# A change to a kernel

A Trainium2 kernel in Tile for eight cores. Each change is traced through the code before it is run; then its result is given, and at the end why.

## The reference

~~~python
import numpy as np
import jax
import jax.numpy as jnp
def _softmax(x, axis=-1):
    return jax.nn.softmax(x, axis=axis)
def _gelu(x):
    return jax.nn.gelu(x, approximate=True)
def _silu(x):
    return jax.nn.silu(x)
def _sigmoid(x):
    return jax.nn.sigmoid(x)
def _layernorm(x, axis=-1, eps=1e-05):
    m = jnp.mean(x, axis=axis, keepdims=True)
    v = jnp.var(x, axis=axis, keepdims=True)
    return (x - m) / jnp.sqrt(v + eps)
def _scatter_add(tgt, idx, src, axis=0):
    return tgt.at[idx].add(src)
def _segment_sum(src, seg, n):
    return jax.ops.segment_sum(src, seg, n)
kernel_name = 'mk_recurrent_d1_jaxref_r8_1de646'
def setup_float32(seed: int=0):
    np.random.seed(seed)
    _w = jnp.asarray
    def _L0_attn_setup():
        import jax, jax.numpy as jnp
        import numpy as np
        import math
        B, S, D, H = (4, 256, 128, 16)
        DK = D // H
        key = jax.random.key(0)
        ks = jax.random.split(key, 5)
        scale = 1.0 / math.sqrt(D)
        return {'x': jax.random.normal(ks[0], (B, S, D), dtype=jnp.float32), 'Wv': jax.random.normal(ks[1], (D, D), dtype=jnp.float32) * scale, 'bv': jax.random.normal(ks[2], (D,), dtype=jnp.float32) * scale, 'Wo': jax.random.normal(ks[3], (D, D), dtype=jnp.float32) * scale, 'bo': jax.random.normal(ks[4], (D,), dtype=jnp.float32) * scale}
    _L0_attn_in = _L0_attn_setup()
    def _L0_ffn_setup():
        import jax, jax.numpy as jnp
        import numpy as np
        E = 8
        TOP_K = 2
        LN_EPS = 1e-05
        def _layernorm(x, g, b):
            mu = jnp.mean(x, axis=-1, keepdims=True)
            var = jnp.var(x, axis=-1, keepdims=True)
            return (x - mu) * jax.lax.rsqrt(var + LN_EPS) * g + b
        key = jax.random.key(0)
        ks = jax.random.split(key, 4)
        B, T, H, HF = (4, 256, 128, 256)
        s_in = 1.0 / np.sqrt(H)
        s_hid = 1.0 / np.sqrt(HF)
        return {'x': jax.random.normal(ks[0], (B, T, H), dtype=jnp.float32), 'ln_g': jnp.ones((H,), dtype=jnp.float32), 'ln_b': jnp.zeros((H,), dtype=jnp.float32), 'rW': jax.random.normal(ks[1], (H, E), dtype=jnp.float32) * s_in, 'rb': jnp.zeros((E,), dtype=jnp.float32), 'W1': jax.random.normal(ks[2], (E, H, HF), dtype=jnp.float32) * s_in, 'b1': jnp.zeros((E, HF), dtype=jnp.float32), 'W2': jax.random.normal(ks[3], (E, HF, H), dtype=jnp.float32) * s_hid, 'b2': jnp.zeros((E, H), dtype=jnp.float32)}
    _L0_ffn_in = _L0_ffn_setup()
    _d = {'L0_attn_x': _L0_attn_in['x'], 'L0_attn_Wv': _L0_attn_in['Wv'], 'L0_attn_bv': _L0_attn_in['bv'], 'L0_attn_Wo': _L0_attn_in['Wo'], 'L0_attn_bo': _L0_attn_in['bo'], 'L0_ffn_ln_g': _L0_ffn_in['ln_g'], 'L0_ffn_ln_b': _L0_ffn_in['ln_b'], 'L0_ffn_rW': _L0_ffn_in['rW'], 'L0_ffn_rb': _L0_ffn_in['rb'], 'L0_ffn_W1': _L0_ffn_in['W1'], 'L0_ffn_b1': _L0_ffn_in['b1'], 'L0_ffn_W2': _L0_ffn_in['W2'], 'L0_ffn_b2': _L0_ffn_in['b2']}
    _x0 = _d['L0_attn_x']
    _d['L0_attn_x'] = jax.random.normal(jax.random.fold_in(jax.random.key(0), 1), (4, 1024, 128), dtype=_x0.dtype)
    del _x0
    return _d
def reference_float32(L0_attn_x, L0_attn_Wv, L0_attn_bv, L0_attn_Wo, L0_attn_bo, L0_ffn_ln_g, L0_ffn_ln_b, L0_ffn_rW, L0_ffn_rb, L0_ffn_W1, L0_ffn_b1, L0_ffn_W2, L0_ffn_b2):
    def _L0_attn_ref(x, Wv, bv, Wo, bo):
        import jax, jax.numpy as jnp
        import numpy as np
        import math
        B, S, D, H = (4, 256, 128, 16)
        DK = D // H
        b, s, d = x.shape
        h, dk = (H, DK)
        p = jnp.einsum('bsd,ed->bse', x, Wv) + bv
        p = p.reshape(b, s, h, dk).transpose(0, 2, 1, 3)
        q = k = v = p
        scores = jnp.einsum('bhqd,bhkd->bhqk', q, k) / math.sqrt(dk)
        attn = jax.nn.softmax(scores, axis=-1)
        out = jnp.einsum('bhqk,bhkd->bhqd', attn, v)
        out = out.reshape(b, s, h * dk)
        return jnp.einsum('bsd,ed->bse', out, Wo) + bo
    def _L0_ffn_ref(x, ln_g, ln_b, rW, rb, W1, b1, W2, b2):
        import jax, jax.numpy as jnp
        import numpy as np
        E = 8
        TOP_K = 2
        LN_EPS = 1e-05
        def _layernorm(x, g, b):
            mu = jnp.mean(x, axis=-1, keepdims=True)
            var = jnp.var(x, axis=-1, keepdims=True)
            return (x - mu) * jax.lax.rsqrt(var + LN_EPS) * g + b
        z = _layernorm(x, ln_g, ln_b)
        logits = jnp.einsum('bth,he->bte', z, rW) + rb
        probs = jax.nn.softmax(logits, axis=-1)
        topv, topi = jax.lax.top_k(probs, TOP_K)
        mask = jnp.sum(jax.nn.one_hot(topi, E, dtype=probs.dtype) * topv[..., None], axis=-2)
        denom = jnp.maximum(jnp.sum(mask, axis=-1, keepdims=True), 1e-08)
        w = mask / denom
        hid = jax.nn.gelu(jnp.einsum('bth,ehf->btef', z, W1) + b1, approximate=False)
        outs = jnp.einsum('btef,efh->bteh', hid, W2) + b2
        mixed = jnp.sum(outs * w[..., None], axis=2)
        return x + mixed
    x = L0_attn_x
    xn = _layernorm(x, axis=-1)
    s = _L0_attn_ref(xn, L0_attn_Wv, L0_attn_bv, L0_attn_Wo, L0_attn_bo)
    g = _silu(_L0_ffn_ref(xn, L0_ffn_ln_g, L0_ffn_ln_b, L0_ffn_rW, L0_ffn_rb, L0_ffn_W1, L0_ffn_b1, L0_ffn_W2, L0_ffn_b2))
    x = x + s * g
    return x
_drawn_inputs = setup_float32
def setup_float32(seed=0):
    import zlib
    import numpy as np
    out = dict(_drawn_inputs(seed))
    spreads = {'L0_ffn_ln_g': (1.0, 0.2),
     'L0_ffn_ln_b': (0.0, 0.1),
     'L0_ffn_rb': (0.0, 0.1),
     'L0_ffn_b1': (0.0, 0.292),
     'L0_ffn_b2': (0.0, 0.1)}
    factors = {}
    for name, (base, spread) in spreads.items():
        noise = np.random.default_rng([zlib.crc32(name.encode()), seed]).standard_normal(out[name].shape)
        drawn = base * np.exp(spread * noise) if base else spread * noise
        out[name] = jnp.asarray(drawn.astype(out[name].dtype))
    for name, factor in factors.items():
        out[name] = (out[name] * factor).astype(out[name].dtype)
    return out
def setup_inputs():
    return {k: jnp.asarray(v).astype(jnp.bfloat16) for k, v in setup_float32(0).items()}
def reference(**inputs):
    out = reference_float32(**{k: v.astype(jnp.float32) for k, v in inputs.items()})
    return jax.tree.map(lambda v: v.astype(jnp.bfloat16), out)
~~~

## The kernel

This version passes the check below.

~~~python
import contextlib
import math
import concourse.bass as bass
from concourse import masks, mybir
from concourse.libnrt import (
    PhysicalAddress,
    get_dma_mask_from_physical,
    logical_to_physical_core_id,
)
from concourse.kernels.custom_comms.operand import DstId, remote_transfer
BF = mybir.dt.bfloat16
F32 = mybir.dt.float32
U32 = mybir.dt.uint32
AF = mybir.ActivationFunctionType
ALU = mybir.AluOpType
AX = mybir.AxisListType
ENG = mybir.EngineType
NODE = 128
EPS = 1e-5
SCALE = 1.0 / math.sqrt(8.0)
SHIFT = 40.0
SAFE = 110.0
_LO = [[(0, 0, 4)], [(1, 1, 3), (3, 3, 1)]]
_HI = [[(0, 4, 4)], [(1, 4, 4)], [(2, 4, 4)], [(3, 4, 4)]]
_MID = [[(2, 2, 2), (6, 6, 2)]]
_END = [[(4, 4, 4)], [(5, 5, 3), (7, 7, 1)]]
ORDER = [_LO + _HI + _MID + _END, _LO[:1] + _HI + _LO[1:] + _END + _MID]
NSTEP = 9
SLOTS = [(1, 0), (2, 0), (3, 0), (4, 0), (5, 0), (6, 0), (7, 0), (5, 1), (6, 1), (7, 1)]
NROWS = [1, 4, 4, 4, 4, 4, 4, 1, 4, 4]
def input_shard_spec():
    return {
        "L0_attn_x": (("core_a", "core_b"), None, None),
        "L0_attn_Wv": ("hbm", None),
        "L0_attn_bv": ("hbm",),
    }
def _phys(logical, parity):
    return logical_to_physical_core_id(logical, parity, trn_type="TRN2")
def _same_map():
    return all(_phys(c, 0) == _phys(c, 1) for c in range(NODE))
def _mask(ps, pd, n, taken=0):
    free = get_dma_mask_from_physical(ps, pd) & ~taken
    mine = [e for e in range(16) if free >> e & 1][:n]
    assert len(mine) == n
    return sum(1 << e for e in mine)
def _send(arm, rank, src, dst, sem, n, taken=0):
    lg = arm.logical % NODE
    pd = _phys(lg - lg % 8 + rank, arm.node_id_4 & 1)
    mask = _mask(arm.pa.phys, pd, n, taken)
    pa = PhysicalAddress.from_phys(pd)
    return (
        remote_transfer(
            dst_ids=[DstId(rid=pa.rid, pnc=pa.pnc)],
            dma_engine_mask=mask,
            remote_sem=sem,
            src=src,
            dst=dst,
        ),
        mask,
    )
def kernel(tc, ins, outs):
    nc = tc.nc
    out = outs[0]
    arms_n = NODE if _same_map() else 4 * NODE
    x = ins["L0_attn_x"]
    W1, W2 = ins["L0_ffn_W1"], ins["L0_ffn_W2"]
    Wo = ins["L0_attn_Wo"]
    with (
        tc.sbuf_pool(name="sb", bufs=1) as sb,
        tc.sbuf_pool(name="eb", bufs=16) as eb,
        tc.sbuf_pool(name="hb", bufs=6) as hbp,
        tc.psum_pool(name="ps", bufs=3) as ps,
        tc.psum_pool(name="pa", bufs=1) as pacc,
        tc.manual_schedule(engines={ENG.PE, ENG.Activation, ENG.DVE, ENG.Pool, ENG.SP}),
    ):
        V, G, A, P = nc.vector, nc.gpsimd, nc.scalar, nc.tensor
        def S(dtype=F32):
            return ps.tile([128, 1024 if dtype == F32 else 2048], dtype, tag="S", name="S")
        def bankA(shape, dtype=F32):
            return pacc.tile(shape, dtype, tag="A", name="bA")
        def bankB(shape, dtype=F32):
            return pacc.tile(shape, dtype, tag="B", name="bB")
        x_sb = sb.tile([128, 8, 128], BF, name="x_sb")
        for g, eng in ((0, nc.sync), (1, A)):
            eng.dma_start(
                out=x_sb[:, 4 * g : 4 * g + 4, :],
                in_=x[0, 512 * g : 512 * g + 512, :].rearrange("(p t) d -> p t d", t=4),
            )
        wv_sb = sb.tile([64, 128], BF, name="wv_sb")
        nc.sync.dma_start(out=wv_sb[:], in_=ins["L0_attn_Wv"][:, :])
        epsb = sb.tile([128, 1], F32, name="epsb")
        rows = sb.tile([32, 128], BF, name="rows")
        V.memset(rows[:], 0.0)
        V.memset(epsb[:], EPS)
        warm = sb.tile([128, 1], F32, name="warm")
        bv = ins["L0_attn_bv"]
        for q in range(2):
            A.dma_start(
                out=rows[q : q + 1, :].rearrange("o (j c) -> o j c", j=4)[:, :, 0:8],
                in_=bv[32 * q : 32 * q + 32].rearrange("(o j k) -> o j k", o=1, j=4),
            )
        A.activation(warm[:], epsb[:], AF.Sqrt)
        nc.sync.dma_start(out=rows[2:18, :], in_=ins["L0_ffn_b1"][:, :].rearrange("e (u f) -> (e u) f", u=2))
        nc.sync.dma_start(out=rows[18:19, :], in_=ins["L0_ffn_ln_g"][:].rearrange("(o d) -> o d", o=1))
        nc.sync.dma_start(out=rows[19:20, :], in_=ins["L0_ffn_ln_b"][:].rearrange("(o d) -> o d", o=1))
        bvb = sb.tile([128, 64], BF, name="bvb")
        nc.sync.dma_start(out=bvb[:], in_=bv[:].partition_broadcast(128))
        wo_sb = sb.tile([128, 128], BF, name="wo_sb")
        rw_sb = sb.tile([128, 8], BF, name="rw_sb")
        rbb = sb.tile([128, 8], BF, name="rbb")
        bob = sb.tile([128, 128], BF, name="bob")
        b2_sb = sb.tile([8, 128], BF, name="b2_sb")
        w1_sb = sb.tile([128, 8, 256], BF, name="w1_sb")
        w2_sb = sb.tile([128, 8, 2, 128], BF, name="w2_sb")
        nc.sync.dma_start(out=rw_sb[:], in_=ins["L0_ffn_rW"][:, :])
        nc.sync.dma_start(out=rbb[:], in_=ins["L0_ffn_rb"][:].partition_broadcast(128))
        nc.sync.dma_start(out=wo_sb[:], in_=Wo[:, :])
        nc.sync.dma_start(out=bob[:], in_=ins["L0_attn_bo"][:].partition_broadcast(128))
        nc.sync.dma_start(out=b2_sb[:], in_=ins["L0_ffn_b2"][:, :])
        ident = sb.tile([128, 128], BF, name="ident")
        masks.make_identity(nc, ident[:])
        wvp = sb.tile([128, 2, 4, 32], BF, name="wvp")
        V.memset(wvp[:], 0.0)
        zero = sb.tile([128, 288], BF, name="zero")
        V.memset(zero[:], 0.0)
        eps2 = sb.tile([128, 1], F32, name="eps2")
        V.memset(eps2[:], EPS * EPS)
        wsel = sb.tile([128, 4, 224], BF, name="wsel")
        V.memset(wsel[:], 0.0)
        vaug = sb.tile([128, 8, 8, 9], BF, name="vaug")
        V.memset(vaug[:], 1.0)
        pid = G.partition_id()
        own0 = (pid % 2) * 4
        vbd_t = sb.tile([128, 28 * 4 * 72], BF, name="vbd")
        G.memset(vbd_t[:].bitcast(U32), 0)
        vbd = vbd_t[:].rearrange("p (a b j h k) -> p a b j h k", a=4, b=4, h=8, k=9)
        identf = sb.tile([128, 128], F32, name="identf")
        Ts, Tp = [], []
        for pr in range(4):
            T_t = sb.tile([128, 2 * 40 * 128], BF, name=f"T{pr}")
            Ts.append(T_t[:].rearrange("p (h s n e) -> p h s e n", h=2, n=128, e=2))
            Tp.append(T_t[:].bitcast(U32).rearrange("p (h s i c) -> p h s i c", h=2, i=4, c=32))
        def clear(pr):
            for s0 in (2, 16):
                G.memset(Tp[pr][:, :, s0 : s0 + 4, 2:4, :], 0)
        st = sb.tile([128, 8, 6], F32, name="st")
        mv = sb.tile([128, 8, 2], F32, name="mv")
        sd = sb.tile([128, 8, 2], F32, name="sd")
        mr = sb.tile([128, 8, 2], F32, name="mr")
        xn = sb.tile([128, 8, 128], BF, name="xn")
        xT = sb.tile([128, 1024], BF, name="xT")
        cols = sb.tile([128, 32], F32, name="cols")
        wvT = sb.tile([128, 64], BF, name="wvT")
        def bn(lo, hi):
            for i in range(lo, hi):
                V.bn_stats(st[:, i, :], x_sb[:, i, :])
        def aggr(lo, hi):
            for i in range(lo, hi):
                V.bn_aggr(mv[:, i, :], st[:, i, :])
            A.activation(sd[:, lo:hi, 0:1], mv[:, lo:hi, 1:2], AF.Sqrt, bias=epsb[:])
            A.activation(sd[:, lo:hi, 1:2], mv[:, lo:hi, 1:2], AF.Sqrt, scale=1.0 + EPS, bias=eps2[:])
        def norm(eng, i):
            eng.tensor_scalar(
                xn[:, i, :], x_sb[:, i, :], mv[:, i, 0:1], mr[:, i, 0:1], op0=ALU.subtract, op1=ALU.mult
            )
        pt = S(BF)
        pw = bankB([128, 96], BF)
        P.transpose(pw[:, 0:64], wv_sb[:], ident[0:64, 0:64])
        A.copy(wvp[:, :, :, 0:8], pw[:, 0:64].rearrange("p (q j k) -> p q j k", q=2, j=4))
        bn(0, 4)
        aggr(0, 4)
        A.copy(wvT[:], pw[:, 0:64])
        P.transpose(pw[:, 64:96], rows[:], ident[0:32, 0:32])
        A.copy(cols[:], pw[:, 64:96])
        bn(4, 8)
        V.reciprocal(mr[:, 0:4, 0:1], sd[:, 0:4, 0:1])
        aggr(4, 8)
        A.activation(warm[:], sd[:, 7, 0:1], AF.Exp, scale=0.0)
        for i, eng in enumerate((V, V, V, G)):
            norm(eng, i)
        for i in range(4):
            P.transpose(pt[:, 128 * i : 128 * i + 128], xn[:, i, :], ident[:])
        V.tensor_copy(xT[:, 0:512], pt[:, 0:512])
        V.reciprocal(mr[:, 4:8, 0:1], sd[:, 4:8, 0:1])
        V.reciprocal(mr[:, :, 1:2], sd[:, :, 1:2])
        norm(V, 4)
        norm(V, 5)
        pTa = sb.tile([128, 2048], BF, name="pTa")
        pT = [pTa[:, 0:1024], pTa[:, 1024:2048]]
        def proj(dst, q, c):
            P.matmul(
                dst,
                lhsT=wvp[:, q, :, :].rearrange("p j k -> p (j k)"),
                rhs=xT[:, 512 * c : 512 * c + 512],
                start=True,
                stop=True,
            )
        pp = bankA([128, 512])
        proj(pp[:], 0, 0)
        A.activation(pT[0][:, 0:512], pp[:], AF.Identity, bias=cols[:, 0:1])
        norm(V, 6)
        norm(V, 7)
        def second_half():
            ptB = bankB([128, 512], BF)
            for i in range(4):
                P.transpose(ptB[:, 128 * i : 128 * i + 128], xn[:, 4 + i, :], ident[:])
            V.tensor_copy(xT[:, 512:1024], ptB[:])
        def project_b(q, c, t):
            proj(t[:], q, c)
            V.tensor_scalar(
                pT[q][:, 512 * c : 512 * c + 512], t[:], cols[:, q : q + 1], None, op0=ALU.add
            )
        x_own = sb.tile([128, 4, 128], BF, name="x_own")
        mro = sb.tile([128, 4, 3], F32, name="mro")
        xno = sb.tile([128, 4, 128], F32, name="xno")
        zh = sb.tile([128, 4, 128], F32, name="zh")
        xnh = sb.tile([128, 4, 128], BF, name="xnh")
        zT = sb.tile([128, 512], F32, name="zT")
        zTb = sb.tile([128, 512], BF, name="zTb")
        zlo = sb.tile([128, 512], BF, name="zlo")
        wT = sb.tile([8, 512], BF, name="wT")
        wdr = nc.dram_tensor("wdr", [8, 512], BF)
        wb = sb.tile([128, 8, 512], BF, name="wb")
        woT = sb.tile([128, 128], BF, name="woT")
        fin = [sb.tile([128, 8, 256], BF, name=f"fin{c}") for c in range(2)]
        o_tok = sb.tile([128, 8, 8, 8], BF, name="o_tok")
        oT = sb.tile([128, 8, 2, 32], BF, name="oT")
        R = {}
        Es = {}
        def scores(n):
            q, s = divmod(n, NSTEP)
            tiles = [S(), S()]
            for j in range(4):
                o = 512 * (j % 2)
                for i, j0, w in ORDER[q][s]:
                    P.matmul(
                        tiles[j // 2][:, o : o + 128 * w],
                        lhsT=pT[q][32 * j : 32 * j + 8, 128 * i : 128 * i + 128],
                        rhs=pT[q][32 * j : 32 * j + 8, 128 * j0 : 128 * (j0 + w)],
                        start=True,
                        stop=True,
                        tile_position=(32 * j, 0),
                    )
                    o += 128 * w
            return tiles
        def exps(n, tiles):
            q, s = divmod(n, NSTEP)
            for pr in range(2):
                E = eb.tile([128, 1024], BF, tag="E", name="E")
                Es[n, pr] = E
                A.activation(E[:], tiles[pr][:], AF.Exp, scale=SCALE, bias=-SHIFT)
        def flips(n):
            q, s = divmod(n, NSTEP)
            for pr in range(2):
                E = Es[n, pr][:].bitcast(U32).rearrange("p (h n c) -> p h n c", h=2, c=32)
                o = 0
                for i, j0, w in ORDER[q][s]:
                    skip = 1 if j0 == i else 0
                    if w > skip:
                        slot = SLOTS.index((j0 + skip, i // 4))
                        V.transpose(
                            Tp[2 * q + pr][:, :, 2 * slot : 2 * (slot + w - skip), i % 4, :],
                            E[:, :, 2 * (o + skip) : 2 * (o + w), :],
                        )
                    o += w
        acc = {}
        def open_acc(q, which):
            t = (bankA if which == "A" else bankB)([128, 4, 8, 9])
            P.matmul(
                t[:].rearrange("p a b c -> p (a b c)"), lhsT=ident[:], rhs=zero[:],
                start=True, stop=False, skip_group_check=True,
            )
            acc[q, which] = t
        def av(n):
            q, s = divmod(n, NSTEP)
            accA = acc[q, "A"]
            for hq in range(4):
                E, o = Es[n, hq // 2], 0
                for i, j0, w in ORDER[q][s]:
                    for j in range(j0, j0 + w):
                        P.matmul(
                            accA[:, hq, j, :],
                            lhsT=E[:, 512 * (hq % 2) + o : 512 * (hq % 2) + o + 128],
                            rhs=vaug[:, i, 4 * q + hq, :],
                            start=False,
                            stop=False,
                            skip_group_check=True,
                        )
                        o += 128
        def low(q, slot, heads=range(4)):
            j, gi = SLOTS[slot]
            nr = NROWS[slot]
            accB = acc[q, "B"][:].rearrange("p h (g a) k -> p h g a k", g=2)
            for hq in heads:
                for b in range(4):
                    P.matmul(
                        accB[0 : 32 * nr, hq, gi, :, :],
                        lhsT=Ts[2 * q + hq // 2][:, hq % 2, 2 * slot + b // 2, b % 2, 0 : 32 * nr],
                        rhs=vbd[:, :, b, j - 1, 4 * q + hq, :],
                        start=False,
                        stop=False,
                        skip_group_check=True,
                    )
        asb = sb.tile([128, 4, 8, 9], F32, name="asb")
        bsb = sb.tile([128, 4, 2, 4, 9], BF, name="bsb")
        bpm = sb.tile([128, 4, 2, 4, 9], BF, name="bpm")
        def spill_a():
            V.tensor_copy(asb[:], acc[0, "A"][:])
        def spill_b(q):
            V.tensor_copy(bsb[:].rearrange("p a g h k -> p h g a k"), acc[q, "B"][:].rearrange("p h (g a) k -> p h g a k", g=2))
        bdr = nc.dram_tensor("bdr", [128, 288], BF)
        def permute():
            nc.sync.dma_start(out=bdr[:, :], in_=bsb[:].rearrange("p a g h k -> p (a g h k)"))
            for a in range(4):
                nc.sync.dma_start(
                    out=bpm[32 * a : 32 * a + 32, :, :, :, :].rearrange("c i g h k -> c i (g h k)"),
                    in_=bdr[:, :].rearrange("(i c) (a n) -> a c i n", i=4, a=4)[a],
                )
        def join():
            V.tensor_tensor(
                asb[:].rearrange("p h (g i) k -> p h g i k", g=2),
                asb[:].rearrange("p h (g i) k -> p h g i k", g=2),
                bpm[:].rearrange("p i g h k -> p h g i k"),
                op=ALU.add,
            )
        def merge(q):
            accA = acc[q, "A"]
            for gi in range(2):
                for i in range(4):
                    for a in range(4):
                        P.matmul(
                            accA[:, :, 4 * gi + i, :],
                            lhsT=wsel[:, i, 96 - 32 * a : 224 - 32 * a],
                            rhs=bsb[:, a, gi, :, :],
                            start=False,
                            stop=False,
                            skip_group_check=True,
                        )
        def normalise(q):
            src = asb if q == 0 else acc[1, "A"]
            rec = sb.tile([128, 4, 8, 1], F32, name=f"rec{q}")
            V.reciprocal(rec[:], src[:, :, :, 8:9])
            V.tensor_tensor(
                o_tok[:, 4 * q : 4 * q + 4, :, :],
                src[:, :, :, 0:8],
                rec[:].to_broadcast([128, 4, 8, 8]),
                op=ALU.mult,
            )
        def turn():
            po = R["po"] = bankA([64, 8, 128], BF)
            for h in range(8):
                P.transpose(po[:, h, :], o_tok[:, h, :, :].rearrange("p i k -> p (i k)"), ident[:])
        def turned(g):
            for m in range(4):
                V.tensor_copy(
                    oT[32 * m : 32 * m + 32, :, g, :],
                    R["po"][32 * g : 32 * g + 32, :, :].rearrange("k h (x m) -> k h m x", m=4)[:, :, m, :],
                )
        def b48(ap):
            return ap.to_broadcast([128, 4, 8])
        def own_norm():
            G.tensor_copy(mro[:, :, 0:1], mv[:, bass.ds(own0, 4), 0:1])
            G.tensor_copy(mro[:, :, 1:3], mr[:, bass.ds(own0, 4), :])
            G.tensor_copy(x_own[:], x_sb[:, bass.ds(own0, 4), :])
            for t in range(4):
                G.tensor_scalar(
                    zh[:, t, :], x_own[:, t, :], mro[:, t, 0:1], mro[:, t, 2:3], op0=ALU.subtract, op1=ALU.mult
                )
        def own_rest():
            for t in range(4):
                G.tensor_scalar(
                    xno[:, t, :], x_own[:, t, :], mro[:, t, 0:1], mro[:, t, 1:2], op0=ALU.subtract, op1=ALU.mult
                )
            G.tensor_copy(xnh[:], xno[:])
        def late_loads():
            nc.sync.dma_start(out=w1_sb[:], in_=W1[:, :, :].rearrange("e d f -> d e f"))
            nc.sync.dma_start(out=w2_sb[:], in_=W2[:, :, :].rearrange("e (u f) h -> f e u h", u=2))
        vdr = nc.dram_tensor("vdr", [128, 504], BF)
        def spread_v():
            nc.sync.dma_start(out=vdr[:, :], in_=vaug[:, 1:8, :, :].rearrange("p j h k -> p (j h k)"))
            for a in range(4):
                nc.sync.dma_start(
                    out=vbd_t[32 * a : 32 * a + 32, 2016 * a : 2016 * a + 2016].rearrange(
                        "m (u n) -> m u n", u=2
                    ),
                    in_=vdr[:, :].rearrange("(u m e) n -> m u (e n)", u=2, e=2),
                )
        def route_z():
            pz = bankB([128, 512])
            for t in range(4):
                P.transpose(pz[:, 128 * t : 128 * t + 128], zh[:, t, :], identf[:])
            V.tensor_scalar(zT[:], pz[:], cols[:, 18:19], cols[:, 19:20], op0=ALU.mult, op1=ALU.add)
            G.tensor_copy(zTb[:], zT[:])
            G.tensor_tensor(zlo[:], zT[:], zTb[:], op=ALU.subtract)
        def route_logits():
            pl = bankB([128, 4, 8])
            for t in range(4):
                c = slice(128 * t, 128 * t + 128)
                P.matmul(pl[:, t, :], lhsT=zTb[:, c], rhs=rw_sb[:], start=True, stop=False)
                P.matmul(pl[:, t, :], lhsT=zlo[:, c], rhs=rw_sb[:], start=False, stop=True)
            lg = R["lg"] = sb.tile([128, 4, 8], F32, name="lg")
            V.tensor_tensor(
                lg[:], pl[:], b48(rbb[:].rearrange("p (o e) -> p o e", o=1)), op=ALU.add
            )
            m = R["m"] = sb.tile([128, 4, 1], F32, name="m")
            V.tensor_reduce(m[:], lg[:], axis=AX.X, op=ALU.max)
            V.tensor_tensor(lg[:], lg[:], b48(m[:]), op=ALU.subtract)
        sq = xno[:].rearrange("p t (n k) -> p (t n) k", k=8)
        over = sb.tile([128, 1], BF, name="over")
        flag = sb.tile([1, 1], mybir.dt.int32, name="flag")
        def check_rows():
            vv = vaug[:, :, :, 0:8].rearrange("p i h k -> p (i h) k")
            G.tensor_tensor(sq, vv, vv, op=ALU.mult)
            for w in (4, 2, 1):
                G.tensor_tensor(sq[:, :, 0:w], sq[:, :, 0:w], sq[:, :, w : 2 * w], op=ALU.add)
        def check_max():
            top = sb.tile([128, 1], F32, name="top")
            V.tensor_reduce(top[:], sq[:, :, 0:1].rearrange("p n o -> p (n o)"), axis=AX.X, op=ALU.max)
            V.tensor_scalar(over[:], top[:], SAFE / SCALE, None, op0=ALU.is_gt)
        def check_flag():
            pf = bankA([1, 1])
            P.matmul(pf[:], lhsT=over[:], rhs=vaug[:, 0, 0, 8:9], start=True, stop=True)
            V.tensor_copy(flag[:], pf[:])
        def route_exp():
            ex = R["ex"] = sb.tile([128, 4, 8], F32, name="ex")
            A.activation(ex[:], R["lg"][:], AF.Exp)
        def route_prob():
            sm = sb.tile([128, 4, 1], F32, name="sm")
            V.tensor_reduce(sm[:], R["ex"][:], axis=AX.X, op=ALU.add)
            V.reciprocal(sm[:], sm[:])
            pr = R["pr"] = sb.tile([128, 4, 8], F32, name="pr")
            G.tensor_tensor(pr[:], R["ex"][:], b48(sm[:]), op=ALU.mult)
        tri = sb.tile([128, 8, 8], F32, name="tri")
        def route_tri():
            G.memset(tri[:], 1.0)
            G.affine_select(
                out=tri[:], in_=tri[:], pattern=[[1, 8], [-1, 8]], compare_op=ALU.is_gt, fill=0.0,
                base=0, channel_multiplier=0,
            )
        def route_cmp():
            pr = R["pr"]
            gt = R["gt"] = sb.tile([128, 4, 8, 8], F32, name="gt")
            eq = sb.tile([128, 4, 8, 8], F32, name="eq")
            mine = pr[:].rearrange("p t (e o) -> p t e o", o=1).to_broadcast([128, 4, 8, 8])
            other = pr[:].rearrange("p t (o e) -> p t o e", o=1).to_broadcast([128, 4, 8, 8])
            V.tensor_tensor(gt[:], other, mine, op=ALU.is_gt)
            V.tensor_tensor(eq[:], other, mine, op=ALU.is_equal)
            G.tensor_tensor(
                eq[:], eq[:],
                tri[:].rearrange("p (o e) f -> p o e f", o=1).to_broadcast([128, 4, 8, 8]), op=ALU.mult,
            )
            G.tensor_tensor(gt[:], gt[:], eq[:], op=ALU.add)
        def route_top():
            rank = sb.tile([128, 4, 8], F32, name="rank")
            V.tensor_reduce(rank[:], R["gt"][:], axis=AX.X, op=ALU.add)
            msk = R["msk"] = sb.tile([128, 4, 8], F32, name="msk")
            V.scalar_tensor_tensor(msk[:], rank[:], 1.5, R["pr"][:], op0=ALU.is_lt, op1=ALU.mult)
            dn = sb.tile([128, 4, 1], F32, name="dn")
            V.tensor_reduce(dn[:], msk[:], axis=AX.X, op=ALU.add)
            V.tensor_scalar(dn[:], dn[:], 1e-8, None, op0=ALU.max)
            V.reciprocal(dn[:], dn[:])
            wtok = R["wtok"] = sb.tile([128, 4, 8], BF, name="wtok")
            G.tensor_tensor(wtok[:], msk[:], b48(dn[:]), op=ALU.mult)
        def route_spread():
            pwt = bankA([128, 640], BF)
            for t in range(4):
                P.transpose(pwt[0:8, 128 * t : 128 * t + 128], R["wtok"][:, t, :], ident[:])
            P.transpose(pwt[:, 512:640], wo_sb[:], ident[:])
            V.tensor_copy(wT[:], pwt[0:8, 0:512])
            V.tensor_copy(woT[:], pwt[:, 512:640])
            nc.sync.dma_start(out=wdr[:, :], in_=wT[:])
            nc.sync.dma_start(
                out=wb[:].rearrange("p e n -> p (e n)"),
                in_=wdr[:, :].rearrange("e n -> (e n)").partition_broadcast(128),
            )
        def fallback():
            rv = nc.values_load(flag[0:1, 0:1], min_val=0, max_val=128)
            with tc.If(rv > 0):
                with tc.For_i(0, 16, 1) as n:
                    q4 = (n // 8) * 4
                    for j in range(4):
                        half = [bankA([128, 512]), bankB([128, 512])]
                        mx = hbp.tile([128, 2], F32, tag="mx", name="mx")
                        E = eb.tile([128, 2, 512], BF, tag="E", name="E")
                        row = slice(32 * j, 32 * j + 8)
                        qr = hbp.tile([8, 128], BF, tag="qr", name="qr", bufs=1)
                        ky = eb.tile([8, 1024], BF, tag="E", name="ky")
                        V.tensor_copy(qr[:], pTa[row, bass.ds(n * 128, 128)])
                        V.tensor_copy(ky[:], pTa[row, bass.ds((n // 8) * 1024, 1024)])
                        for c in range(2):
                            P.matmul(
                                half[c][:],
                                lhsT=qr[:],
                                rhs=ky[:, 512 * c : 512 * c + 512],
                                start=True,
                                stop=True,
                            )
                            V.tensor_reduce(mx[:, c : c + 1], half[c][:], axis=AX.X, op=ALU.max)
                        V.tensor_tensor(mx[:, 0:1], mx[:, 0:1], mx[:, 1:2], op=ALU.max)
                        V.tensor_scalar(mx[:, 0:1], mx[:, 0:1], -SCALE, None, op0=ALU.mult)
                        for c in range(2):
                            A.activation(E[:, c, :], half[c][:], AF.Exp, scale=SCALE, bias=mx[:, 0:1])
                        pe = bankA([128, 8, 128], BF)
                        for k in range(8):
                            P.transpose(pe[:, k, :], E[:, k // 4, 128 * (k % 4) : 128 * (k % 4) + 128], ident[:])
                        ET = eb.tile([128, 8, 128], BF, tag="E", name="ET")
                        V.tensor_copy(ET[:], pe[:])
                        oa = bankB([128, 9])
                        for k in range(8):
                            P.matmul(
                                oa[:],
                                lhsT=ET[:, k, :],
                                rhs=vaug[:, k, bass.ds(q4 + j, 1), :].rearrange("p o k -> p (o k)"),
                                start=(k == 0),
                                stop=(k == 7),
                            )
                        V.reciprocal(mx[:, 1:2], oa[:, 8:9])
                        V.tensor_scalar(
                            o_tok[:].rearrange("p h i k -> p (h i) k")[:, bass.ds((q4 + j) * 8 + n % 8, 1), :],
                            oa[:, 0:8].rearrange("p (o k) -> p o k", o=1),
                            mx[:, 1:2],
                            None,
                            op0=ALU.mult,
                        )
        with contextlib.ExitStack() as stack:
            lows = {0: [], 1: []}
            def run_lows(q, k):
                for _ in range(min(k, len(lows[q]))):
                    slot, hq = lows[q].pop(0)
                    low(q, slot, [hq])
            def add_lows(q, *slots):
                lows[q] += [(s, h) for s in slots for h in range(4)]
            def step(n, early=None, mid=None):
                t = scores(n)
                exps(n, t)
                if early:
                    early()
                flips(n)
            t = scores(0)
            exps(0, t)
            own_norm()
            second_half()
            G.tensor_copy(identf[:], ident[:])
            for pr in range(4):
                clear(pr)
            t = scores(1)
            exps(1, t)
            project_b(0, 1, bankA([128, 512]))
            pv = bankB([128, 8, 8, 8])
            for i in range(8):
                P.matmul(
                    pv[:, i, :, :], lhsT=xT[:, 128 * i : 128 * i + 128], rhs=wvT[:], start=True, stop=True
                )
            V.tensor_tensor(
                vaug[:, :, :, 0:8],
                pv[:],
                bvb[:].rearrange("p (o h k) -> p o h k", o=1, h=8).to_broadcast([128, 8, 8, 8]),
                op=ALU.add,
            )
            flips(0)
            spread_v()
            late_loads()
            t = scores(2)
            exps(2, t)
            project_b(1, 0, bankA([128, 512]))
            route_z()
            flips(1)
            t = scores(3)
            exps(3, t)
            project_b(1, 1, bankA([128, 512]))
            flips(2)
            check_rows()
            t = scores(4)
            exps(4, t)
            open_acc(0, "A")
            av(0)
            av(1)
            route_logits()
            flips(3)
            route_tri()
            G.tensor_copy(wsel[:, :, 96:128], ident[:].rearrange("p (i c) -> p i c", i=4))
            t = scores(5)
            exps(5, t)
            route_exp()
            av(2)
            av(3)
            open_acc(0, "B")
            flips(4)
            route_prob()
            t = scores(6)
            exps(6, t)
            flips(5)
            route_cmp()
            av(4)
            add_lows(0, 0, 1, 3, 4, 5, 6)
            run_lows(0, 7)
            t = scores(7)
            exps(7, t)
            flips(6)
            route_top()
            av(5)
            run_lows(0, 8)
            t = scores(8)
            exps(8, t)
            check_max()
            flips(7)
            add_lows(0, 2)
            av(6)
            run_lows(0, 8)
            own_rest()
            t = scores(9)
            exps(9, t)
            flips(8)
            av(7)
            add_lows(0, 7)
            run_lows(0, 8)
            t = scores(10)
            exps(10, t)
            av(8)
            spill_a()
            flips(9)
            check_flag()
            add_lows(0, 8, 9)
            run_lows(0, 40)
            t = scores(11)
            exps(11, t)
            spill_b(0)
            permute()
            route_spread()
            flips(10)
            open_acc(1, "B")
            add_lows(1, 0)
            run_lows(1, 4)
            for c in range(2):
                G.memset(fin[c][:].rearrange("p r n -> p (r n)").bitcast(U32), 0)
            cc = stack.enter_context(
                tc.collective(replica_groups=[list(range(8))], shared_outs=[fin[0][:], fin[1][:]], sems=2)
            )
            t = scores(12)
            exps(12, t)
            flips(11)
            open_acc(1, "A")
            av(9)
            av(10)
            t = scores(13)
            exps(13, t)
            flips(12)
            av(11)
            t = scores(14)
            exps(14, t)
            flips(13)
            av(12)
            add_lows(1, 3, 4, 5, 6)
            run_lows(1, 5)
            t = scores(15)
            exps(15, t)
            flips(14)
            av(13)
            run_lows(1, 7)
            t = scores(16)
            exps(16, t)
            flips(15)
            join()
            normalise(0)
            av(14)
            add_lows(1, 1, 7)
            run_lows(1, 7)
            t = scores(17)
            exps(17, t)
            flips(16)
            av(15)
            run_lows(1, 40)
            flips(17)
            def project():
                sp = bankA([128, 4, 128])
                oTf = oT[:].rearrange("k h g x -> k (h g x)").rearrange("k (p t) -> k t p", t=4)
                for t in range(4):
                    P.matmul(sp[:, t, :], lhsT=oTf[:, t, :], rhs=woT[:], start=True, stop=True)
                s_sb = sb.tile([128, 4, 128], BF, name="s_sb")
                V.tensor_tensor(
                    s_sb[:], sp[:],
                    bob[:].rearrange("p (o d) -> p o d", o=1).to_broadcast([128, 4, 128]), op=ALU.add,
                )
                return s_sb
            W1o, mixt = {}, {}
            def up(e):
                ph = W1o[e] = S()
                for u in range(2):
                    P.matmul(
                        ph[:, 512 * u : 512 * u + 512],
                        lhsT=w1_sb[:, e, 128 * u : 128 * u + 128],
                        rhs=zTb[:],
                        start=True,
                        stop=True,
                    )
            hws = {}
            def act(e):
                for u in range(2):
                    k = 2 * e + u
                    hid = hbp.tile([128, 512], BF, tag="hid", name="hid")
                    hw = hbp.tile([128, 512], BF, tag="hw", name="hw")
                    A.activation(
                        hid[:], W1o[e][:, 512 * u : 512 * u + 512], AF.Gelu, bias=cols[:, 2 + k : 3 + k]
                    )
                    eng = G if k in (5, 9) else V
                    eng.tensor_tensor(hw[:], hid[:], wb[:, e, :], op=ALU.mult)
                    hws[e, u] = hw
            def down(e):
                for u in range(2):
                    for t in range(4):
                        P.matmul(
                            mixt["m"][:, t, :],
                            lhsT=hws[e, u][:, 128 * t : 128 * t + 128],
                            rhs=w2_sb[:, e, u, :],
                            start=False,
                            stop=False,
                            skip_group_check=True,
                        )
            up(0)
            add_lows(1, 8)
            run_lows(1, 4)
            av(16)
            add_lows(1, 2, 9)
            run_lows(1, 40)
            spill_b(1)
            up(1)
            av(17)
            merge(1)
            normalise(1)
            up(2)
            fallback()
            act(0)
            mix = mixt["m"] = bankB([128, 4, 128])
            P.matmul(
                mix[:].rearrange("p t d -> p (t d)"), lhsT=ident[:],
                rhs=xnh[:].rearrange("p t d -> p (t d)"),
                start=True, stop=False, skip_group_check=True,
            )
            for t in range(4):
                P.matmul(
                    mix[:, t, :], lhsT=wT[:, 128 * t : 128 * t + 128], rhs=b2_sb[:],
                    start=False, stop=False, skip_group_check=True,
                )
            turn()
            up(3)
            act(1)
            turned(0)
            down(0)
            up(4)
            act(2)
            turned(1)
            down(1)
            up(5)
            act(3)
            s_sb = project()
            down(2)
            for e in range(4, 8):
                if e + 2 < 8:
                    up(e + 2)
                act(e)
                down(e - 1)
            down(7)
            gate = sb.tile([128, 4, 128], BF, name="gate")
            res = sb.tile([128, 4, 128], BF, name="res")
            hs = [slice(0, 2), slice(2, 4)]
            for h in hs:
                A.activation(gate[:, h, :], mix[:, h, :], AF.Silu)
                V.tensor_tensor(gate[:, h, :], gate[:, h, :], s_sb[:, h, :], op=ALU.mult)
                V.tensor_tensor(res[:, h, :], gate[:, h, :], x_own[:, h, :], op=ALU.add)
            def gathered(c):
                nc.sync.dma_start(
                    out=out[:, :, :].rearrange("b (h p t) d -> p (b h) t d", h=2, t=4)[
                        :, 1:8, 2 * c : 2 * c + 2, :
                    ],
                    in_=fin[c][:].rearrange("p r (t d) -> p r t d", t=2)[:, 1:8, :, :],
                )
            nc.scalar.dma_start(out=out[0, 0:512, :].rearrange("(p t) d -> p t d", t=4), in_=res[:])
            for phase in range(3):
                for arm in tc.SwitchCoreId([ENG.Pool], n=arms_n):
                    rank = arm.logical % 8
                    if phase < 2 and rank > 0:
                        src = res[:, hs[phase], :].rearrange("p t d -> p (t d)")
                        a, _ = _send(arm, 0, src, fin[phase][:, rank, :], cc.sems[phase].sem, 8)
                        cc.remote_dma_fused([a])
                    if phase == 0 and rank == 0:
                        cc.wait_entry_barrier(synchronizes=[fin[0][:], fin[1][:]])
                    if phase > 0 and rank == 0:
                        cc.wait_inc(cc.sems[phase - 1], 56, acquire=[fin[phase - 1][:]])
                if phase > 0:
                    gathered(phase - 1)
~~~

## The check

Each version is built for the chip and then run in the instruction-level simulator with its race detector on. The run must end, and the outputs must be finite and agree with the reference within bounds. A version can fail by a data race, a semaphore race, a deadlock, NaN or inf, wrong values, a read of memory that it has not written, or a refusal by the build. The simulator fills memory that was never written with NaN and refuses most reads of bytes that still belong to an earlier tile. Tile gives a tile its slot at its first write; tiles of one tag take their slots in the order in which the code first writes them, while other ready work may be reordered; a deadlock over slots is found when the kernel is built.

## Change 1, to the kernel above

~~~diff
--- before.py
+++ after.py
@@ -24,7 +24,7 @@
 _HI = [[(0, 4, 4)], [(1, 4, 4)], [(2, 4, 4)], [(3, 4, 4)]]
 _MID = [[(2, 2, 2), (6, 6, 2)]]
 _END = [[(4, 4, 4)], [(5, 5, 3), (7, 7, 1)]]
-ORDER = [_LO + _HI + _MID + _END, _LO[:1] + _HI + _LO[1:] + _END + _MID]
+ORDER = [_LO + _MID + _HI + _END, _HI + _END + _MID + _LO]
 NSTEP = 9
 SLOTS = [(1, 0), (2, 0), (3, 0), (4, 0), (5, 0), (6, 0), (7, 0), (5, 1), (6, 1), (7, 1)]
 NROWS = [1, 4, 4, 4, 4, 4, 4, 1, 4, 4]
@@ -121,12 +121,10 @@
         masks.make_identity(nc, ident[:])
         wvp = sb.tile([128, 2, 4, 32], BF, name="wvp")
         V.memset(wvp[:], 0.0)
-        zero = sb.tile([128, 288], BF, name="zero")
+        zero = sb.tile([128, 512], BF, name="zero")
         V.memset(zero[:], 0.0)
         eps2 = sb.tile([128, 1], F32, name="eps2")
         V.memset(eps2[:], EPS * EPS)
-        wsel = sb.tile([128, 4, 224], BF, name="wsel")
-        V.memset(wsel[:], 0.0)
         vaug = sb.tile([128, 8, 8, 9], BF, name="vaug")
         V.memset(vaug[:], 1.0)
         pid = G.partition_id()
@@ -264,29 +262,32 @@
                         )
                     o += w
         acc = {}
-        def open_acc(q, which):
-            t = (bankA if which == "A" else bankB)([128, 4, 8, 9])
+        def open_a(q, half):
+            acc[q, half] = bankA([128, 512])
+            P.matmul(acc[q, half][:], lhsT=ident[:], rhs=zero[:], start=True, stop=False, skip_group_check=True)
+        def open_b(q):
+            t = acc[q, "B"] = bankB([128, 4, 8, 9])
             P.matmul(
-                t[:].rearrange("p a b c -> p (a b c)"), lhsT=ident[:], rhs=zero[:],
+                t[:].rearrange("p a b c -> p (a b c)"), lhsT=ident[:], rhs=zero[:, 0:288],
                 start=True, stop=False, skip_group_check=True,
             )
-            acc[q, which] = t
-        def av(n):
+        def av(n, half):
             q, s = divmod(n, NSTEP)
-            accA = acc[q, "A"]
-            for hq in range(4):
-                E, o = Es[n, hq // 2], 0
-                for i, j0, w in ORDER[q][s]:
-                    for j in range(j0, j0 + w):
+            o = 0
+            for i, j0, w in ORDER[q][s]:
+                if j0 // 4 == half:
+                    c = 128 * (j0 % 4)
+                    for hq in range(4):
                         P.matmul(
-                            accA[:, hq, j, :],
-                            lhsT=E[:, 512 * (hq % 2) + o : 512 * (hq % 2) + o + 128],
-                            rhs=vaug[:, i, 4 * q + hq, :],
+                            acc[q, half][32 * hq : 32 * hq + 9, c : c + 128 * w],
+                            lhsT=vaug[:, i, 4 * q + hq, :],
+                            rhs=Es[n, hq // 2][:, 512 * (hq % 2) + o : 512 * (hq % 2) + o + 128 * w],
                             start=False,
                             stop=False,
+                            tile_position=(0, 32 * hq),
                             skip_group_check=True,
                         )
-                        o += 128
+                o += 128 * w
         def low(q, slot, heads=range(4)):
             j, gi = SLOTS[slot]
             nr = NROWS[slot]
@@ -301,43 +302,38 @@
                         stop=False,
                         skip_group_check=True,
                     )
-        asb = sb.tile([128, 4, 8, 9], F32, name="asb")
+        aT = [sb.tile([128, 512], BF, name=f"aT{c}") for c in range(2)]
         bsb = sb.tile([128, 4, 2, 4, 9], BF, name="bsb")
-        bpm = sb.tile([128, 4, 2, 4, 9], BF, name="bpm")
-        def spill_a():
-            V.tensor_copy(asb[:], acc[0, "A"][:])
+        def spill_a(q, half):
+            V.tensor_copy(aT[half][:], acc[q, half][:])
         def spill_b(q):
             V.tensor_copy(bsb[:].rearrange("p a g h k -> p h g a k"), acc[q, "B"][:].rearrange("p h (g a) k -> p h g a k", g=2))
-        bdr = nc.dram_tensor("bdr", [128, 288], BF)
-        def permute():
-            nc.sync.dma_start(out=bdr[:, :], in_=bsb[:].rearrange("p a g h k -> p (a g h k)"))
-            for a in range(4):
-                nc.sync.dma_start(
-                    out=bpm[32 * a : 32 * a + 32, :, :, :, :].rearrange("c i g h k -> c i (g h k)"),
-                    in_=bdr[:, :].rearrange("(i c) (a n) -> a c i n", i=4, a=4)[a],
-                )
-        def join():
-            V.tensor_tensor(
-                asb[:].rearrange("p h (g i) k -> p h g i k", g=2),
-                asb[:].rearrange("p h (g i) k -> p h g i k", g=2),
-                bpm[:].rearrange("p i g h k -> p h g i k"),
-                op=ALU.add,
-            )
         def merge(q):
-            accA = acc[q, "A"]
+            accC = acc[q, "C"] = bankA([128, 4, 8, 9])
+            for i in range(8):
+                P.matmul(
+                    accC[:, :, i, :],
+                    lhsT=aT[i // 4][:, 128 * (i % 4) : 128 * (i % 4) + 128],
+                    rhs=ident[:].rearrange("p (h k) -> p h k", h=4)[:, :, 0:9],
+                    start=True,
+                    stop=False,
+                    skip_group_check=True,
+                )
+            accg = accC[:].rearrange("p h (g i) k -> p g i h k", g=2)
             for gi in range(2):
                 for i in range(4):
                     for a in range(4):
                         P.matmul(
-                            accA[:, :, 4 * gi + i, :],
-                            lhsT=wsel[:, i, 96 - 32 * a : 224 - 32 * a],
+                            accg[32 * a : 32 * a + 32, gi, i, :, :],
+                            lhsT=ident[:, 32 * i : 32 * i + 32],
                             rhs=bsb[:, a, gi, :, :],
                             start=False,
                             stop=False,
+                            tile_position=(0, 32 * a),
                             skip_group_check=True,
                         )
         def normalise(q):
-            src = asb if q == 0 else acc[1, "A"]
+            src = acc[q, "C"]
             rec = sb.tile([128, 4, 8, 1], F32, name=f"rec{q}")
             V.reciprocal(rec[:], src[:, :, :, 8:9])
             V.tensor_tensor(
@@ -572,65 +568,63 @@
             check_rows()
             t = scores(4)
             exps(4, t)
-            open_acc(0, "A")
-            av(0)
-            av(1)
+            open_a(0, 0)
+            av(0, 0)
+            av(1, 0)
+            av(2, 0)
             route_logits()
             flips(3)
+            spill_a(0, 0)
             route_tri()
-            G.tensor_copy(wsel[:, :, 96:128], ident[:].rearrange("p (i c) -> p i c", i=4))
             t = scores(5)
             exps(5, t)
             route_exp()
-            av(2)
-            av(3)
-            open_acc(0, "B")
+            open_b(0)
+            open_a(0, 1)
+            av(2, 1)
+            av(3, 1)
             flips(4)
             route_prob()
             t = scores(6)
             exps(6, t)
             flips(5)
             route_cmp()
-            av(4)
-            add_lows(0, 0, 1, 3, 4, 5, 6)
-            run_lows(0, 7)
+            av(4, 1)
+            add_lows(0, 0, 1, 2)
+            run_lows(0, 8)
             t = scores(7)
             exps(7, t)
             flips(6)
             route_top()
-            av(5)
+            av(5, 1)
+            add_lows(0, 3, 4, 5, 6)
             run_lows(0, 8)
             t = scores(8)
             exps(8, t)
             check_max()
             flips(7)
-            add_lows(0, 2)
-            av(6)
+            av(6, 1)
             run_lows(0, 8)
             own_rest()
             t = scores(9)
             exps(9, t)
             flips(8)
-            av(7)
+            av(7, 1)
             add_lows(0, 7)
             run_lows(0, 8)
             t = scores(10)
             exps(10, t)
-            av(8)
-            spill_a()
+            av(8, 1)
+            spill_a(0, 1)
             flips(9)
-            check_flag()
             add_lows(0, 8, 9)
             run_lows(0, 40)
             t = scores(11)
             exps(11, t)
             spill_b(0)
-            permute()
+            flips(10)
+            check_flag()
             route_spread()
-            flips(10)
-            open_acc(1, "B")
-            add_lows(1, 0)
-            run_lows(1, 4)
             for c in range(2):
                 G.memset(fin[c][:].rearrange("p r n -> p (r n)").bitcast(U32), 0)
             cc = stack.enter_context(
@@ -638,39 +632,41 @@
             )
             t = scores(12)
             exps(12, t)
+            merge(0)
+            normalise(0)
             flips(11)
-            open_acc(1, "A")
-            av(9)
-            av(10)
+            open_b(1)
             t = scores(13)
             exps(13, t)
             flips(12)
-            av(11)
+            open_a(1, 1)
+            av(9, 1)
+            av(10, 1)
+            av(11, 1)
+            add_lows(1, 3, 4, 5, 6)
+            run_lows(1, 4)
             t = scores(14)
             exps(14, t)
             flips(13)
-            av(12)
-            add_lows(1, 3, 4, 5, 6)
-            run_lows(1, 5)
+            av(12, 1)
+            run_lows(1, 8)
             t = scores(15)
             exps(15, t)
             flips(14)
-            av(13)
-            run_lows(1, 7)
+            av(13, 1)
+            add_lows(1, 7)
+            run_lows(1, 8)
             t = scores(16)
             exps(16, t)
             flips(15)
-            join()
-            normalise(0)
-            av(14)
-            add_lows(1, 1, 7)
-            run_lows(1, 7)
+            av(14, 1)
+            add_lows(1, 8)
+            run_lows(1, 4)
             t = scores(17)
             exps(17, t)
+            av(15, 1)
+            spill_a(1, 1)
             flips(16)
-            av(15)
-            run_lows(1, 40)
-            flips(17)
             def project():
                 sp = bankA([128, 4, 128])
                 oTf = oT[:].rearrange("k h g x -> k (h g x)").rearrange("k (p t) -> k t p", t=4)
@@ -717,17 +713,23 @@
                             skip_group_check=True,
                         )
             up(0)
-            add_lows(1, 8)
-            run_lows(1, 4)
-            av(16)
-            add_lows(1, 2, 9)
+            add_lows(1, 9)
+            run_lows(1, 40)
+            open_a(1, 0)
+            av(15, 0)
+            av(16, 0)
+            up(1)
+            add_lows(1, 0)
+            run_lows(1, 40)
+            av(17, 0)
+            flips(17)
+            spill_a(1, 0)
+            up(2)
+            add_lows(1, 1, 2)
             run_lows(1, 40)
             spill_b(1)
-            up(1)
-            av(17)
             merge(1)
             normalise(1)
-            up(2)
             fallback()
             act(0)
             mix = mixt["m"] = bankB([128, 4, 128])
~~~

### Trace

1. Hunks in order.
 - `ORDER` is permuted for both q.
 - `zero` grows to 512 columns; `wsel` goes.
 - `open_acc` becomes `open_a` (tag A, [128,512] F32, one bank) and `open_b` (tag B).
 - `av` is transposed: the output is `acc[q, half][32*hq : 32*hq+9, ...]`, with `vaug` stationary and E moving.
 - `asb`, `bpm`, `bdr`, `permute` and `join` go; `aT[0..1]` (BF) come.
 - `merge` builds a new bank-A tile `accC` from `aT`, then adds `bsb`; `normalise` reads `acc[q,"C"]`.
 - The main schedule moves `av`, lows, spills, `check_flag`, `merge` and `normalise`.

2. `ORDER`. q=0 has 2+1+4+2 = 9 steps and q=1 has 4+2+1+2 = 9, matching `NSTEP`. Does `scores(2)`, now `(2,2,2),(6,6,2)`, read `pT[0]` columns 768:1024 too early? `project_b(0, 1, ...)` is issued after `exps(1, t)` and before `scores(2)`, so those bytes have a writer. `scores(9)` reads all of `pT[1]`, written by `project_b(1,0)` and `project_b(1,1)` at steps 2 and 3. Closed.

3. Coverage by `av`.
 - q=0, half 0: steps 0, 1 and the first entry of step 2, called as `av(0,0)`, `av(1,0)`, `av(2,0)`.
 - q=0, half 1: `(6,6,2)` of step 2, then 3 to 8, called as `av(2,1)` to `av(8,1)`.
 - q=1, half 1: 9 to 14 and `av(15,1)`; half 0: `av(15,0)`, `av(16,0)`, `av(17,0)`.
 - The offset `o` advances by `128 * w` for skipped entries as well, so `av(2,1)` reads E from column 256. Complete.

4. Lows against flips.
 - For q=0, slot 2 needs flips 0, 1, 2 and is added after `flips(5)`. Slots 3–6 need flips 3–6 and are added after `flips(6)`. Slot 7 needs flips 7 and is added after `flips(8)`. Slots 8 and 9 need flips 7, 8 and 2, and are added after `flips(9)`.
 - For q=1, slots 3–6 need flips 9–12 and come after `flips(12)`. Slot 7 needs 13, slot 8 needs 13 and 14, slot 9 needs 13–15; all are added later than that. Slot 0 needs `flips(16)` and runs after it. Slots 1 and 2 need 15, 16 and 17, and are added after `flips(17)`.
 - Rows that no flip writes in slots 1, 2, 8 and 9 were zeroed by `clear`. Nothing is unwritten.

5. Slots and deadlock. Tag A, one buffer, runs in this order: `open_a(0,0)`, `spill_a(0,0)`, `open_a(0,1)`, `spill_a(0,1)`, `check_flag`, `route_spread`, `accC` and `normalise(0)`, `open_a(1,1)`, `spill_a(1,1)`, `open_a(1,0)`, `spill_a(1,0)`, `accC`. Each opener on PE waits on a DVE read issued earlier than any DVE work that needs later PE output: `spill_a(0,0)` follows `flips(3)`, which needs only `exps(3)`. Tag E has 16 slots, 8 steps: `exps(10)` waits for both `av(2,*)`, issued by step 5; `exps(17)` waits for `av(9,1)`, issued at step 13. Tag B: `open_b(0)` waits on the add in `route_logits`, and `open_b(1)` on `spill_b(0)`. No cycle.

6. Operands of `av`. The stationary `vaug[:, i, head, :]` is K=128, M=9; the output starts at partition 32*hq with `tile_position=(0, 32 * hq)`, which agrees; N is at most 512. Partitions 9..31 of each quadrant hold zeros from `open_a`'s full [128,512] write, so `spill_a` reads written data. The `start=True` there sets bits on all four quadrants, so `start=False` adds. `zero` supplies 512 columns. `aT` in BF rounds by about 2^-9, of the same order as `o_tok`'s own rounding. Closed.

7. `merge`, indices. The first loop gives `accC[token, h, i, k] = aT[i//4][32h+k, token]`, which is right. The second takes `ident[:, 32*i : 32*i+32]`, so output partition 32a+c receives `bsb[32i+c, a, gi]`, the same map that `wsel` made. Columns are h, k in both operands.

8. `merge`, flags. All eight matmuls of the first loop say `start=True`, and all write one bank of tag A on 128 partitions. What do the written-bits look like afterwards? The Trainium skill's PSUM page says a matmul with the first flag clears the bits, not the data, over the whole 2 KiB bank on the quadrants it writes, then sets those of its own output.
 - i=0: bank cleared, columns `(h, 0, k)` set.
 - i=1: bank cleared, so the bits of i=0 go; columns `(h, 1, k)` set.
 - i=7: bank cleared; only columns `(h, 7, k)` remain set.
 The data of i=0..6 stays, with clear bits.

9. Second loop, `start=False`. At gi=0, i=0, a=0 the output is partitions 0..31, columns `(h, 0, k)`, where the bit is clear. The same page says such a matmul overwrites where the bit is clear. So the A part is replaced by `bsb` alone. Each a has its own quadrant, so each (quadrant, column) is written once: a=1, 2, 3 overwrite likewise. The middle trip gi=1, i=0 overwrites block 4. The last trip, gi=1, i=3 (block 7), finds its bits set and adds. Does anything restore the bits between the loops? No matmul stands between them, and `skip_group_check=True` is set on both. Seven of eight query blocks lose the A sum.

10. What remains for block i is the B part, keys of blocks j > i only. The diagonal block and all keys of lower blocks are gone from numerator and denominator. With q = k = v the diagonal carries each token's own large score, so `o_tok` differs strongly. Is a division by zero possible? Block 6 still has the 128 keys of block 7, with exp(s·SCALE − 40) near e-17, well inside range. Block 7 has a B part of zero but keeps its A part. The result is finite. `merge(1)` repeats the loss for the other four heads.

11. Does `fallback` hide it? It runs only if `flag` counts rows over `SAFE`; nothing in the diff alters that, and the data is of ordinary size. The error reaches `turn`, `project`, `s_sb` and `res`.

12. Weighing. Order, slots, lows, `av` and shapes all close. The one fault is the repeated `start=True` in one bank in `merge`, followed by accumulation; it is certain on every schedule, since PE writes PSUM in issue order. It raises no error and yields finite numbers. The forecast is that the run ends and the comparison with the reference fails.

Verdict before the run: it gives wrong values (chance of passing: 4 in 100).

### Result

The version gave wrong values.

~~~text
AssertionError: relative error 4.070856e-01 > 2e-2
assert 0.4070856076263472 < 0.02
~~~

## Trying a fix

Steps 8 to 10 found this fault: the relative error of 4.070856e-01 against the bound 2e-2 is the loss of the A sums in seven of eight blocks of `accC`. A repair can clear the bank's bits once, before all eight; a zero opener as in `open_b` also writes every column.

~~~diff
--- before.py
+++ after.py
@@ -311,4 +311,8 @@
         def merge(q):
             accC = acc[q, "C"] = bankA([128, 4, 8, 9])
+            P.matmul(
+                accC[:].rearrange("p a b c -> p (a b c)"), lhsT=ident[:], rhs=zero[:, 0:288],
+                start=True, stop=False, skip_group_check=True,
+            )
             for i in range(8):
                 P.matmul(
@@ -316,5 +320,5 @@
                     lhsT=aT[i // 4][:, 128 * (i % 4) : 128 * (i % 4) + 128],
                     rhs=ident[:].rearrange("p (h k) -> p h k", h=4)[:, :, 0:9],
-                    start=True,
+                    start=False,
                     stop=False,
                     skip_group_check=True,
~~~

The opener writes zero to all 288 columns on 128 partitions and sets their bits, so the eight A matmuls and the B matmuls after them all add. It takes no new tile or space, and the opener has the same wait on bank A as the former first matmul. What remains is the bfloat16 rounding of `aT` and any index slip hidden by the large error; the maps in steps 3 and 7 hold, so a pass is likely. Chance of passing: 94 in 100.

The patched version passed the check.

The run confirms that with one zero opener and eight `start=False` matmuls the outputs stay within the bounds; it says nothing of a chip, where the patched version was not run. The patch cures the fault and keeps the whole change. It gives up no overlap, only adding one matmul to each `merge`. Likely also enough, though untested: no opener and `start=(i == 0)` in the first loop.

## Why change 1 failed

The rule is on the Trainium skill's PSUM page, measured on trn2: a first-flag matmul clears the bits of its whole bank on the quadrants it writes, and a later unflagged one overwrites where they are clear. A chip would be harmed too, with no error raised. Before the change the old `open_acc` made one full `start=True` write over all 288 columns, and every later matmul into that tile, those of `merge(1)` included, had `start=False`.

The trace in hindsight. The forecast holds, for the right cause: steps 8 and 9 decide it. The patched version has the same `ORDER`, `av` and schedule, which settles that the places closed in steps 2 to 7 fail nothing in this check.

One statement is false, without consequence. Step 2 says "`scores(9)` reads all of `pT[1]`". Its one entry is `(0, 4, 4)`, so it reads only columns 0:128 and 512:1024; both halves are written at steps 2 and 3, so the place stays closed.

To carry over. When several matmuls fill column blocks of one PSUM bank and a later group adds onto them, check that only the first matmul in that bank and quadrant carries `start=True`; each further one clears the bits of the blocks before it.
